# Row gathers of the edge passes taken out of the loops and issued straight from the resident index tables; finer save batches in the attention pass

A Trainium2 kernel in raw Bass, reviewed for correctness before it was run.

## The reference

~~~python
import numpy as np
import jax
import jax.numpy as jnp
def _softmax(x, axis=-1):
    return jax.nn.softmax(x, axis=axis)
def _gelu(x):
    return jax.nn.gelu(x, approximate=True)
def _silu(x):
    return jax.nn.silu(x)
def _sigmoid(x):
    return jax.nn.sigmoid(x)
def _layernorm(x, axis=-1, eps=1e-05):
    m = jnp.mean(x, axis=axis, keepdims=True)
    v = jnp.var(x, axis=axis, keepdims=True)
    return (x - m) / jnp.sqrt(v + eps)
def _scatter_add(tgt, idx, src, axis=0):
    return tgt.at[idx].add(src)
def _segment_sum(src, seg, n):
    return jax.ops.segment_sum(src, seg, n)
kernel_name = 'mk_gnn_preln_d4_gnn_r32_c1ab6c'
def setup_inputs(seed: int=0):
    np.random.seed(seed)
    _w = jnp.asarray
    def _rec_inputs():
        import jax
        import jax.numpy as jnp
        _gk = jax.random.key(seed)
        x = -0.0003713 + 1 * jax.random.normal(jax.random.fold_in(_gk, 1), (3125, 128), jnp.float32)
        _s = jax.random.randint(jax.random.fold_in(_gk, 2), (50000,), 0, 3125, jnp.int32)
        _d = jax.random.randint(jax.random.fold_in(_gk, 3), (50000,), 0, 3125, jnp.int32)
        _loop = jnp.arange(3125, dtype=jnp.int32)
        src = jnp.concatenate([_s, _d, _loop])
        dst = jnp.concatenate([_d, _s, _loop])
        _o = jnp.argsort(dst, stable=True)
        src = src[_o]
        dst = dst[_o]
        edge_type_8 = jax.random.randint(jax.random.fold_in(_gk, 13), (103125,), 0, 8, jnp.int32)
        return (x, src, dst, edge_type_8)
    x, src, dst, edge_type_8 = _rec_inputs()
    def _L0_gnn_setup():
        import jax, jax.numpy as jnp
        import numpy as np
        N_NODES = 3125
        N_EDGES = 50000
        D_IN = 128
        D_OUT = 128
        EPS = 1e-05
        key = jax.random.key(seed)
        ks = jax.random.split(key, 5)
        x = jax.random.normal(ks[0], (N_NODES, D_IN), dtype=jnp.float32)
        edge_index = jax.random.randint(ks[1], (2, N_EDGES), 0, N_NODES, dtype=jnp.int64)
        scale = 1.0 / np.sqrt(D_IN)
        W_root = jax.random.normal(ks[2], (D_IN, D_OUT), dtype=jnp.float32) * scale
        W_rel = jax.random.normal(ks[3], (D_IN, D_OUT), dtype=jnp.float32) * scale
        b_rel = jax.random.normal(ks[4], (D_OUT,), dtype=jnp.float32) * 0.01
        gamma = jnp.ones((D_OUT,), dtype=jnp.float32)
        beta = jnp.zeros((D_OUT,), dtype=jnp.float32)
        return {'x': x, 'edge_index': edge_index, 'W_root': W_root, 'W_rel': W_rel, 'b_rel': b_rel, 'gamma': gamma, 'beta': beta}
    _L0_gnn_all = _L0_gnn_setup()
    _L0_gnn_in = {k: v for k, v in _L0_gnn_all.items() if k in ('W_root', 'W_rel', 'b_rel', 'gamma', 'beta')}
    del _L0_gnn_all
    def _L1_gnn_setup():
        import jax, jax.numpy as jnp
        import numpy as np
        N_NODES = 50000
        N_EDGES = 25000
        D_IN = 128
        D_HID = 128
        key = jax.random.key(seed)
        ks = jax.random.split(key, 9)
        s_in = 1.0 / np.sqrt(D_IN)
        s_hid = 1.0 / np.sqrt(D_HID)
        return {'x': jax.random.normal(ks[0], (N_NODES, D_IN), dtype=jnp.float32), 'W_self0': jax.random.normal(ks[1], (D_HID, D_IN), dtype=jnp.float32) * s_in, 'W_neigh0': jax.random.normal(ks[2], (D_HID, D_IN), dtype=jnp.float32) * s_in, 'b0': jnp.zeros((D_HID,), dtype=jnp.float32), 'W_self1': jax.random.normal(ks[3], (D_HID, D_HID), dtype=jnp.float32) * s_hid, 'W_neigh1': jax.random.normal(ks[4], (D_HID, D_HID), dtype=jnp.float32) * s_hid, 'b1': jnp.zeros((D_HID,), dtype=jnp.float32), 'edge_src': jax.random.randint(ks[5], (N_EDGES,), 0, N_NODES, dtype=jnp.int32), 'edge_dst': jax.random.randint(ks[6], (N_EDGES,), 0, N_NODES, dtype=jnp.int32)}
    _L1_gnn_all = _L1_gnn_setup()
    _L1_gnn_in = {k: v for k, v in _L1_gnn_all.items() if k in ('W_self0', 'W_neigh0', 'b0', 'W_self1', 'W_neigh1', 'b1')}
    del _L1_gnn_all
    def _L2_gnn_setup():
        import jax, jax.numpy as jnp
        import numpy as np
        N, E, DIM, HEADS = (1250, 20000, 128, 8)
        HD = DIM // HEADS
        NEG_SLOPE = 0.2
        key = jax.random.key(seed)
        ks = jax.random.split(key, 10)
        s = 1.0 / np.sqrt(DIM)
        return {'x': jax.random.normal(ks[0], (N, DIM), dtype=jnp.float32), 'edge_index': jax.random.randint(ks[1], (2, E), 0, N, dtype=jnp.int64), 'W_src': jax.random.normal(ks[2], (DIM, DIM), dtype=jnp.float32) * s, 'b_src': jnp.zeros((DIM,), dtype=jnp.float32), 'W_dst': jax.random.normal(ks[3], (DIM, DIM), dtype=jnp.float32) * s, 'b_dst': jnp.zeros((DIM,), dtype=jnp.float32), 'att': jax.random.normal(ks[4], (HEADS, HD), dtype=jnp.float32) * (1.0 / np.sqrt(HD)), 'bias_out': jnp.zeros((DIM,), dtype=jnp.float32), 'ln_gamma': jnp.ones((DIM,), dtype=jnp.float32), 'ln_beta': jnp.zeros((DIM,), dtype=jnp.float32)}
    _L2_gnn_all = _L2_gnn_setup()
    _L2_gnn_in = {k: v for k, v in _L2_gnn_all.items() if k in ('W_src', 'b_src', 'W_dst', 'b_dst', 'att', 'bias_out', 'ln_gamma', 'ln_beta')}
    del _L2_gnn_all
    def _L3_gnn_setup():
        import jax, jax.numpy as jnp
        import numpy as np
        N_ENT = 3125
        def _rgcn_layer(x, W, SW, b, src, dst, rel):
            xt = jnp.einsum('nd,rde->rne', x, W)
            msg = xt[rel, src]
            agg = jax.ops.segment_sum(msg, dst, num_segments=x.shape[0])
            return jax.nn.relu(agg + x @ SW + b)
        key = jax.random.key(seed)
        ks = jax.random.split(key, 8)
        d, R, E = (128, 8, 18750)
        scale = 1.0 / np.sqrt(d)
        return {'entity_emb': jax.random.normal(ks[0], (N_ENT, d), dtype=jnp.float32), 'w1': jax.random.normal(ks[1], (R, d, d), dtype=jnp.float32) * scale, 'sl1': jax.random.normal(ks[2], (d, d), dtype=jnp.float32) * scale, 'b1': jnp.zeros((d,), dtype=jnp.float32), 'w2': jax.random.normal(ks[3], (R, d, d), dtype=jnp.float32) * scale, 'sl2': jax.random.normal(ks[4], (d, d), dtype=jnp.float32) * scale, 'b2': jnp.zeros((d,), dtype=jnp.float32), 'edge_index': jax.random.randint(ks[5], (2, E), 0, N_ENT, dtype=jnp.int64), 'edge_type': jax.random.randint(ks[6], (E,), 0, R, dtype=jnp.int64)}
    _L3_gnn_all = _L3_gnn_setup()
    _L3_gnn_in = {k: v for k, v in _L3_gnn_all.items() if k in ('w1', 'sl1', 'b1', 'w2', 'sl2', 'b2')}
    del _L3_gnn_all
    return {'x': x, 'src': src, 'dst': dst, 'edge_type_8': edge_type_8, 'L0_gnn_W_root': _L0_gnn_in['W_root'], 'L0_gnn_W_rel': _L0_gnn_in['W_rel'], 'L0_gnn_b_rel': _L0_gnn_in['b_rel'], 'L0_gnn_gamma': _L0_gnn_in['gamma'], 'L0_gnn_beta': _L0_gnn_in['beta'], 'L1_gnn_W_self0': _L1_gnn_in['W_self0'], 'L1_gnn_W_neigh0': _L1_gnn_in['W_neigh0'], 'L1_gnn_b0': _L1_gnn_in['b0'], 'L1_gnn_W_self1': _L1_gnn_in['W_self1'], 'L1_gnn_W_neigh1': _L1_gnn_in['W_neigh1'], 'L1_gnn_b1': _L1_gnn_in['b1'], 'L2_gnn_W_src': _L2_gnn_in['W_src'], 'L2_gnn_b_src': _L2_gnn_in['b_src'], 'L2_gnn_W_dst': _L2_gnn_in['W_dst'], 'L2_gnn_b_dst': _L2_gnn_in['b_dst'], 'L2_gnn_att': _L2_gnn_in['att'], 'L2_gnn_bias_out': _L2_gnn_in['bias_out'], 'L2_gnn_ln_gamma': _L2_gnn_in['ln_gamma'], 'L2_gnn_ln_beta': _L2_gnn_in['ln_beta'], 'L3_gnn_w1': _L3_gnn_in['w1'], 'L3_gnn_sl1': _L3_gnn_in['sl1'], 'L3_gnn_b1': _L3_gnn_in['b1'], 'L3_gnn_w2': _L3_gnn_in['w2'], 'L3_gnn_sl2': _L3_gnn_in['sl2'], 'L3_gnn_b2': _L3_gnn_in['b2']}
def reference(x, src, dst, edge_type_8, L0_gnn_W_root, L0_gnn_W_rel, L0_gnn_b_rel, L0_gnn_gamma, L0_gnn_beta, L1_gnn_W_self0, L1_gnn_W_neigh0, L1_gnn_b0, L1_gnn_W_self1, L1_gnn_W_neigh1, L1_gnn_b1, L2_gnn_W_src, L2_gnn_b_src, L2_gnn_W_dst, L2_gnn_b_dst, L2_gnn_att, L2_gnn_bias_out, L2_gnn_ln_gamma, L2_gnn_ln_beta, L3_gnn_w1, L3_gnn_sl1, L3_gnn_b1, L3_gnn_w2, L3_gnn_sl2, L3_gnn_b2):
    import jax
    import jax.numpy as jnp
    def _L0_gnn_ref(x, edge_index, W_root, W_rel, b_rel, gamma, beta):
        import jax, jax.numpy as jnp
        import numpy as np
        N_NODES = 3125
        N_EDGES = 50000
        D_IN = 128
        D_OUT = 128
        EPS = 1e-05
        src = edge_index[0]
        dst = edge_index[1]
        aggr = jax.ops.segment_sum(x[src], dst, num_segments=x.shape[0])
        h = aggr @ W_rel + b_rel + x @ W_root
        mean = jnp.mean(h, axis=0)
        var = jnp.mean(jnp.square(h - mean), axis=0)
        h_norm = (h - mean) * jax.lax.rsqrt(var + EPS) * gamma + beta
        return jax.nn.relu(h_norm)
    def _L1_gnn_ref(x, W_self0, W_neigh0, b0, W_self1, W_neigh1, b1, edge_src, edge_dst):
        import jax, jax.numpy as jnp
        import numpy as np
        N_NODES = 50000
        N_EDGES = 25000
        D_IN = 128
        D_HID = 128
        N = x.shape[0]
        deg = jax.ops.segment_sum(jnp.ones(edge_dst.shape, dtype=x.dtype), edge_dst, num_segments=N)
        inv_deg = (1.0 / jnp.maximum(deg, 1.0))[:, None]
        def sage_conv(h, W_self, W_neigh, b):
            agg = jax.ops.segment_sum(h[edge_src], edge_dst, num_segments=N) * inv_deg
            return h @ W_self.T + agg @ W_neigh.T + b
        h = jax.nn.relu(sage_conv(x, W_self0, W_neigh0, b0))
        h = sage_conv(h, W_self1, W_neigh1, b1)
        return h
    def _L2_gnn_ref(x, edge_index, W_src, b_src, W_dst, b_dst, att, bias_out, ln_gamma, ln_beta):
        import jax, jax.numpy as jnp
        import numpy as np
        N, E, DIM, HEADS = (1250, 20000, 128, 8)
        HD = DIM // HEADS
        NEG_SLOPE = 0.2
        n = x.shape[0]
        loops = jnp.arange(n, dtype=edge_index.dtype)
        src = jnp.concatenate([edge_index[0], loops])
        dst = jnp.concatenate([edge_index[1], loops])
        xs = (x @ W_src + b_src).reshape(n, HEADS, HD)
        xd = (x @ W_dst + b_dst).reshape(n, HEADS, HD)
        e = xs[src] + xd[dst]
        e = jnp.where(e >= 0, e, NEG_SLOPE * e)
        logits = jnp.einsum('ehc,hc->eh', e, att)
        m = jax.ops.segment_max(logits, dst, num_segments=n)
        ex = jnp.exp(logits - m[dst])
        denom = jax.ops.segment_sum(ex, dst, num_segments=n)
        alpha = ex / denom[dst]
        msg = xs[src] * alpha[:, :, None]
        out = jax.ops.segment_sum(msg, dst, num_segments=n)
        out = out.reshape(n, DIM) + bias_out
        h = out + x
        mu = jnp.mean(h, axis=-1, keepdims=True)
        var = jnp.var(h, axis=-1, keepdims=True)
        h = (h - mu) / jnp.sqrt(var + 1e-05) * ln_gamma + ln_beta
        return jax.nn.gelu(h, approximate=False)
    def _L3_gnn_ref(entity_emb, w1, sl1, b1, w2, sl2, b2, edge_index, edge_type):
        import jax, jax.numpy as jnp
        import numpy as np
        N_ENT = 3125
        def _rgcn_layer(x, W, SW, b, src, dst, rel):
            xt = jnp.einsum('nd,rde->rne', x, W)
            msg = xt[rel, src]
            agg = jax.ops.segment_sum(msg, dst, num_segments=x.shape[0])
            return jax.nn.relu(agg + x @ SW + b)
        src, dst = (edge_index[0], edge_index[1])
        x = _rgcn_layer(entity_emb, w1, sl1, b1, src, dst, edge_type)
        x = _rgcn_layer(x, w2, sl2, b2, src, dst, edge_type)
        return x
    edge_index = jnp.stack([src, dst])
    h = jnp.maximum(_layernorm(x, axis=-1), 0.0)
    x = x + _L0_gnn_ref(h, edge_index, L0_gnn_W_root, L0_gnn_W_rel, L0_gnn_b_rel, L0_gnn_gamma, L0_gnn_beta)
    h = jnp.maximum(_layernorm(x, axis=-1), 0.0)
    x = x + _L1_gnn_ref(h, L1_gnn_W_self0, L1_gnn_W_neigh0, L1_gnn_b0, L1_gnn_W_self1, L1_gnn_W_neigh1, L1_gnn_b1, src, dst)
    h = jnp.maximum(_layernorm(x, axis=-1), 0.0)
    x = x + _L2_gnn_ref(h, edge_index, L2_gnn_W_src, L2_gnn_b_src, L2_gnn_W_dst, L2_gnn_b_dst, L2_gnn_att, L2_gnn_bias_out, L2_gnn_ln_gamma, L2_gnn_ln_beta)
    h = jnp.maximum(_layernorm(x, axis=-1), 0.0)
    x = x + _L3_gnn_ref(h, L3_gnn_w1, L3_gnn_sl1, L3_gnn_b1, L3_gnn_w2, L3_gnn_sl2, L3_gnn_b2, edge_index, edge_type_8)
    return x
_drawn_inputs = setup_inputs
def setup_inputs(seed=0):
    import zlib
    import numpy as np
    out = dict(_drawn_inputs(seed))
    spreads = {'L0_gnn_gamma': (1.0, 0.2),
     'L0_gnn_beta': (0.0, 0.1),
     'L1_gnn_b0': (0.0, 0.1),
     'L1_gnn_b1': (0.0, 0.1),
     'L2_gnn_b_src': (0.0, 0.1),
     'L2_gnn_b_dst': (0.0, 2.0),
     'L2_gnn_bias_out': (0.0, 0.1),
     'L2_gnn_ln_gamma': (1.0, 0.2),
     'L2_gnn_ln_beta': (0.0, 0.1),
     'L3_gnn_b1': (0.0, 0.449),
     'L3_gnn_b2': (0.0, 2.0)}
    factors = {'L0_gnn_b_rel': 64.0, 'L2_gnn_W_dst': 26.407}
    for name, (base, spread) in spreads.items():
        noise = np.random.default_rng([zlib.crc32(name.encode()), seed]).standard_normal(out[name].shape)
        drawn = base * np.exp(spread * noise) if base else spread * noise
        out[name] = jnp.asarray(drawn.astype(out[name].dtype))
    for name, factor in factors.items():
        out[name] = (out[name] * factor).astype(out[name].dtype)
    return out
~~~

## The kernel before

This version passed the check below.

Parts that the change does not touch are left out, as marked.

~~~python
from contextlib import ExitStack
import concourse.bass as bass
from concourse import mybir
F32 = mybir.dt.float32
I32 = mybir.dt.int32
ALU = mybir.AluOpType
ACT = mybir.ActivationFunctionType
AX = mybir.AxisListType
ENG = mybir.EngineType
P = 128
N = 3125
E = 103125
NT = -(-N // P)
NP = NT * P
LAST = N - (NT - 1) * P
ET = -(-E // P)
U = 13
IT = ET // U
GROUPS = ((0, 7), (7, U))
BATCHES = ((0, 3), (3, 7), (7, 10), (10, U))
SPAN = ((0, 7), (7, U))
PAIR = 4096
W = PAIR + P
R = 8
HEADS = 8
HD = P // HEADS
NCH = 8
CH = NP // NCH
EPS = 1e-5
BIG = 1e30
LEAD = 4
assert N < PAIR and PAIR * (N + 1) < 1 << 24
assert ET % U == 0 and ET * P >= E and CH * 4 <= 2048
class Lane:
    def __init__(self, eng, sem):
        self.eng, self.sem, self.n = eng, sem, 0
    def after(self, *marks):
        if self.n:
            self.eng.wait_ge(self.sem, self.n)
        for sem, n in marks:
            self.eng.wait_ge(sem, n)
        return self.eng
    def need(self, *marks):
        for sem, n in marks:
            self.eng.wait_ge(sem, n)
        return self.eng
    def did(self, ins):
        ins.then_inc(self.sem, 1)
# ... lines 49 to 61 left out
def build(nc, a, out):
    with ExitStack() as ctx:
        def sem(name):
            return ctx.enter_context(nc.semaphore(name))
        def sb(name, shape, dt=F32):
            return ctx.enter_context(nc.sbuf_tensor(name, shape, dt))
        V = Lane(nc.vector, sem("s_dve"))
        A = Lane(nc.scalar, sem("s_act"))
        T = Lane(nc.tensor, sem("s_pe"))
        G = Lane(nc.gpsimd, sem("s_pool"))
        s_tick = sem("s_tick")
        hot_n, mm_n, add_n = sem("s_onehot"), sem("s_product"), sem("s_added")
        tr_n, trc_n, rl_n, lk_n = sem("s_hotT"), sem("s_hotT_copied"), sem("s_relu"), sem("s_leaky")
        lg_n, lgc_n = sem("s_logits"), sem("s_logits_copied")
        s_idx = [sem(f"s_idx{g}") for g in range(len(GROUPS))]
        s_row = [sem(f"s_row{k}") for k in range(U)]
        s_win = [sem(f"s_win{k}") for k in range(U)]
        s_save = [sem(f"s_save{g}") for g in range(len(GROUPS))]
        s_lgout = sem("s_logits_out")
        s_lp = [sem("s_probA"), sem("s_probB")]
        s_xe = [sem("s_rowsA"), sem("s_rowsB")]
        msg_n, pb_n = sem("s_msg"), sem("s_pbc")
        cnt = {}
        START = 16
        for s in (s_lgout, *s_save, *s_idx, *s_row, *s_win, *s_lp, *s_xe):
            cnt[s] = 0
        for s in (hot_n, mm_n, add_n, tr_n, trc_n, rl_n, lk_n, lg_n, lgc_n, msg_n, pb_n):
            nc.vector.sem_inc(s, START)
            cnt[s] = START
        X = sb("X", [P, NT, P])
        H = sb("H", [P, NT, P])
        HT = sb("HT", [P, NP])
        B1 = sb("B1", [P, NT, P])
        B1T = B1[:, :, :].rearrange("p t d -> p (t d)")
        invdeg = sb("invdeg", [P, NP])
        acc = sb("acc", [P, 2, W])
        buffers = sb("edge_buffers", [P, 4, U, P])
        rows = buffers[:, 0]
        hot = buffers[:, 1]
        win = buffers[:, 2]
        pbc = buffers[:, 3]
        hotT = pbc
        srcs = sb("srcs", [P, ET + U], I32)
        relidx = sb("relidx", [P, ET + U], I32)
        rel = sb("rel", [P, ET + U])
        d0 = sb("d0", [P, ET + U + 1], I32)
        d0two = sb("d0two", [1, ET + U], I32)
        idx = [sb(f"idx{g}", [P, hi - lo], I32) for g, (lo, hi) in enumerate(GROUPS)]
        iota_i = sb("iota_i", [P, P], I32)
        iota = sb("iota", [P, P])
        ident = sb("ident", [P, P])
        ones = sb("ones", [P, P])
        Wt = {n: sb("w_" + n, [P, P]) for n in ("L0_rel", "L0_root", "L1_s0", "L1_n0", "L1_s1", "L1_n1",
                                                "L3_sl1", "L3_sl2")}
        wrel = sb("wrel", [P, R, P])
        bcol = {n: sb("c_" + n, [P, 1]) for n in ("L0_b_rel", "L0_gamma", "L0_beta", "L2_att")}
        bfull = {n: sb("f_" + n, [P, P]) for n in ("L1_b0", "L1_b1", "L3_b1", "L3_b2", "L2_bias_out",
                                                   "L2_ln_gamma", "L2_ln_beta")}
        w_sd = sb("w_sd", [P, 2 * P])
        b_sd = sb("b_sd", [P, 2 * P])
# ... lines 122 to 131 left out
        lst = sb("lst", [P, ET])
        dstr = {n: sb("dstr_" + n, [P, ET], I32) for n in ("own", "prev", "next")}
        car = sb("car", [P, 2 * HEADS])
        cs = sb("cs", [HEADS, 4, P])
        pb = [ctx.enter_context(nc.psum_tensor(f"bank{i}", [P, 512], F32)) for i in range(8)]
        stage = [b[:, 0:R, :] for b in (rows, hot, win, pbc)]
        def dram(name, shape):
            return nc.dram_tensor(name, shape, F32, kind="Internal").ap()
        tabs = [dram(f"tab{i}", [NP, P]) for i in range(3)]
        xs_t, xd_t = dram("xs_t", [NP, P]), dram("xd_t", [W, P])
        rel_t = dram("rel_t", [R * NP, P])
        xs_e = dram("xs_e", [IT, P, U, P])
        lg_e = dram("lg_e", [ET * P, HEADS])
        pr_e = dram("pr_e", [ET * P, HEADS])
# ... lines 146 to 148 left out
        mz = V.did(V.after().memset(X[:, NT - 1, :], 0.0))
        mz2 = V.did(V.after().memset(srcs[:, ET:ET + U], 0))
        V.did(V.after().memset(rel[:, ET:ET + U], 0.0))
        V.did(V.after().memset(relidx[:, ET:ET + U], 0))
# ... lines 153 to 156 left out
        s_x.did(nc.sync.dma_start(X[0:LAST, NT - 1, :], a["x"][(NT - 1) * P:N, :]))
        typ = B1T[:, 0:ET].bitcast(I32)
        dcol = B1T[:, ET:2 * ET].bitcast(I32)
        nc.sync.wait_ge(*d0z)
        s_in.did(nc.sync.dma_start(srcs[:, 0:ET], a["src_col"]))
        s_in.did(nc.sync.dma_start(typ, a["type_col"]))
        s_in.did(nc.sync.dma_start(dcol, a["dst_col"]))
        s_in.did(nc.sync.dma_start(d0[:, 0:ET], a["dst_first"].to_broadcast([P, ET])))
        for n in ("own", "prev", "next"):
            s_par.did(nc.sync.dma_start(dstr[n][:, :], a["dst_" + n]))
        raw = {"L1_s0": a["L1_gnn_W_self0"], "L1_n0": a["L1_gnn_W_neigh0"],
               "L1_s1": a["L1_gnn_W_self1"], "L1_n1": a["L1_gnn_W_neigh1"]}
        wraw = {n: win[:, j, :] for j, n in enumerate(raw)}
        for n, src in raw.items():
            s_par.did(nc.sync.dma_start(wraw[n], src))
# ... lines 172 to 213 left out
        def groups(per_bank=4):
            for g in range(0, NT, per_bank):
                b = 4 + rot[0] % 4
                rot[0] += 1
                yield b, list(range(g, min(g + per_bank, NT)))
        def turn(src_tiles, evac, *marks):
            T.need(*marks)
            for b, tiles in groups():
                T.need(last_evac[b])
                for j, t in enumerate(tiles):
                    m = T.did(nc.tensor.transpose(pb[b][:, j * P:(j + 1) * P], src_tiles(t), ident[:, :]))
                last_evac[b] = evac(pb[b][:, 0:len(tiles) * P], tiles, m)
        def product(terms, evac, *marks, per_bank=4):
            T.need(*marks)
            for b, tiles in groups(per_bank):
                T.need(last_evac[b])
                w = 512 // per_bank
                for j, t in enumerate(tiles):
                    for n, (lhs, rhs) in enumerate(terms):
                        m = nc.tensor.matmul(pb[b][:, j * w:(j + 1) * w], lhs[:, t * P:(t + 1) * P], rhs,
                                             start=(n == 0), stop=(n == len(terms) - 1))
                    m = T.did(m)
                last_evac[b] = evac(pb[b][:, 0:len(tiles) * w], tiles, m)
        def tiles_of(arr, tiles):
            return arr[:, tiles[0]:tiles[-1] + 1, :].rearrange("p t d -> p (t d)")
# ... lines 239 to 245 left out
        def add_to_x(ps, tiles, m):
            V.after(m)
            xv = tiles_of(X, tiles)
            return V.did(nc.vector.tensor_tensor(xv, xv, ps, ALU.add))
        def plus_row(dst, row, then=None):
            def evac(ps, tiles, m):
                V.after(m)
                w = row.shape[1]
                rb = row[:, :].unsqueeze(1).to_broadcast([P, len(tiles), w])
                m = V.did(nc.vector.tensor_tensor(dst[:, tiles[0]:tiles[-1] + 1, :],
                                                  ps.rearrange("p (t d) -> p t d", d=w), rb, ALU.add))
                return then(tiles, m) if then else m
            return evac
        def plus_own(ps, tiles, m):
# ... lines 260 to 262 left out
            return m
        def bc(col):
            return col.unsqueeze(2).to_broadcast([P, NT, P])
        def normalise(src, dst):
            V.did(V.after().tensor_reduce(st["sum"][:, :], src[:, :, :], AX.X, ALU.add))
            V.did(V.after().tensor_scalar(st["mean"][:, :], st["sum"][:, :], 1.0 / P, None, ALU.mult))
            m = V.did(V.after().tensor_tensor(dst[:, :, :], src[:, :, :], bc(st["mean"][:, :]), ALU.subtract))
            m = A.did(A.after(m).activation(B1[:, :, :], dst[:, :, :], ACT.Square))
            V.did(V.after(m).tensor_reduce(st["var"][:, :], B1[:, :, :], AX.X, ALU.add))
            m = V.did(V.after().tensor_scalar(st["var"][:, :], st["var"][:, :], 1.0 / P, EPS, ALU.mult, ALU.add))
            m = A.did(A.after(m).activation(st["sd"][:, :], st["var"][:, :], ACT.Sqrt))
            return V.did(V.after(m).reciprocal(st["rstd"][:, :], st["sd"][:, :]))
        def pre_norm():
            normalise(X, H)
            return V.did(V.after().scalar_tensor_tensor(out=H[:, :, :], in0=H[:, :, :], scalar=0.0,
                                                        in1=bc(st["rstd"][:, :]), op0=ALU.max, op1=ALU.mult))
        s_tab = Dma(sem("s_tab"))
        def write_table(tab, src, mark):
            nc.sync.wait_ge(*mark)
            return s_tab.did(nc.sync.dma_start(tab.rearrange("(t p) d -> p t d", p=P), src[:, :, :]))
        def load_idx(table, g, col, eng=nc.sync):
            lo, hi = GROUPS[g]
            return eng.dma_start(idx[g][:, :], table[:, bass.ds(col + lo, hi - lo)])
        def group_of(k):
            return next(g for g, (lo, hi) in enumerate(GROUPS) if lo <= k < hi)
        def quiet(eng, s, n):
            eng.wait_ge(s, n)
            eng.sem_inc(s_tick, 1)
        def one_hot(k, col):
            return nc.vector.tensor_scalar(hot[:, k, :], iota[:, :], rel[:, bass.ds(col, 1)], None, ALU.is_equal)
        def first_hots():
            for k in range(LEAD):
                one_hot(k, k).then_inc(hot_n, 1)
        def clear_acc(n):
            ins = V.after().memset(acc[:, 0:n, 0:NP + P], 0.0)
            ins.then_inc(add_n, 1)
            cnt[add_n] += 1
        def first_nodes(eng, tile):
            pairs = d0two[0:1, bass.ds(tile, (U + 1) // 2, step=2)]
            _, two = nc.values_load_multi_w_load_instructions(pairs, engines=(eng,), min_val=0,
                                                              max_val=N * (PAIR + 1))
            return [v for w in two for v in (w % PAIR, w // PAIR)]
        def add_window(k, i, first, base, mmbase, n):
            nc.vector.wait_ge(mm_n, mmbase + i * U + (k + 1))
            nc.vector.wait_ge(add_n, base + i * U + k)
            av = acc[:, 0:n, bass.ds(first, P)]
            pv = pb[k % 4][:, 0:n * P].rearrange("p (a w) -> p a w", a=n)
            nc.vector.tensor_tensor(av, av, pv, ALU.add).then_inc(add_n, 1)
        def bank_free(k, i, base):
            nc.tensor.wait_ge(add_n, base + i * U + (k - 3 if k else 0))
        def first_idx(table, *marks):
            for m in marks:
                nc.sync.wait_ge(*m)
            nc.sync.wait_ge(mm_n, cnt[mm_n])
            for g in range(len(GROUPS)):
                nc.sync.wait_ge(s_idx[g], cnt[s_idx[g]])
                load_idx(table, g, 0).then_inc(s_idx[g], 16)
                cnt[s_idx[g]] += 16
        def edge_sum(table, index, ready, with_degree=False, beside=None):
            n = 2 if with_degree else 1
            clear_acc(n)
            first_idx(index, tabled)
            nc.gpsimd.wait_ge(*ready)
            V.after()
            first_hots()
            if beside:
                beside()
            base = {s: cnt[s] for s in (hot_n, mm_n, add_n, *s_idx, *s_row)}
            with nc.Fori(0, IT, engines=(ENG.SP, ENG.Pool, ENG.PE, ENG.DVE)) as i:
                for g, (lo, hi) in enumerate(GROUPS):
                    quiet(nc.sync, mm_n, base[mm_n] + i * U + hi)
                    load_idx(index, g, i * U + U).then_inc(s_idx[g], 16)
                for k in range(U):
                    g = group_of(k)
                    c = k - GROUPS[g][0]
                    if c == 0:
                        quiet(nc.gpsimd, s_idx[g], base[s_idx[g]] + i * 16)
                    nc.gpsimd.indirect_dma_start(
                        rows[:, k, :], None, table[:, :],
                        bass.IndirectOffsetOnAxis(ap=idx[g][:, c:c + 1], axis=0)).then_inc(s_row[k], 16)
                first = first_nodes(ENG.DVE, i * U)
                for k in range(U):
                    nc.tensor.wait_ge(hot_n, base[hot_n] + i * U + (k + 1))
                    bank_free(k, i, base[add_n])
                    nc.tensor.wait_ge(s_row[k], base[s_row[k]] + i * 16 + 16)
                    m = nc.tensor.matmul(pb[k % 4][:, 0:P], rows[:, k, :], hot[:, k, :], start=True, stop=True)
                    if with_degree:
                        m = nc.tensor.matmul(pb[k % 4][:, P:2 * P], ones[:, :], hot[:, k, :], start=True, stop=True)
                    m.then_inc(mm_n, 1)
                    one_hot((k + LEAD) % U, i * U + (k + LEAD)).then_inc(hot_n, 1)
                    add_window(k, i, first[k], base[add_n], base[mm_n], n)
            cnt[hot_n] += ET + LEAD
            cnt[mm_n] += ET
            cnt[add_n] += ET
            for s in s_idx + s_row:
                cnt[s] += 16 * IT
            V.need((add_n, cnt[add_n]), (hot_n, cnt[hot_n]))
            return (add_n, cnt[add_n])
        AT = acc[:, 0, 0:NP]
        DG = acc[:, 1, 0:NP]
        V.need(s_x.now())
        h = pre_norm()
        tab = write_table(tabs[0], H, h)
        turn(lambda t: H[:, t, :], to(HT, cols_of), h)
        summed = edge_sum(tabs[0], srcs, tab, with_degree=True)
        for c in range(NCH):
            b = 4 + c % 4
# ... lines 370 to 377 left out
        V.did(V.after(A.now()).tensor_reduce(bn["sum"][:, :], uT, AX.X, ALU.add))
        V.did(V.after().tensor_scalar(bn["mean"][:, :], bn["sum"][:, :], 1.0 / N, None, ALU.mult))
        m = V.did(V.after().tensor_scalar(B1T[:, :], B1T[:, :], bn["mean"][:, 0:1], None, ALU.subtract))
        m = A.did(A.after(m, T.now()).activation(HT[:, 0:N], uT, ACT.Square))
        V.did(V.after(m).tensor_reduce(bn["ss"][:, :], HT[:, 0:N], AX.X, ALU.add))
# ... lines 383 to 390 left out
        A.need(T.now())
        tab = write_table(tabs[1], H, h)
        turn(lambda t: H[:, t, :], to(HT, cols_of), h)
        def own1():
            product([(HT, Wt["L1_s0"][:, :])], plus_row(B1, bfull["L1_b0"]), A.now())
            V.did(V.after().tensor_scalar(invdeg[:, :], DG, 1.0, None, ALU.max))
            V.did(V.after().reciprocal(invdeg[:, :], invdeg[:, :]))
        edge_sum(tabs[1], srcs, tab, beside=own1)
        m = V.did(V.after().tensor_tensor(AT, AT, invdeg[:, :], ALU.mult))
        V.need(tab)
        product([(AT, Wt["L1_n0"][:, :])], plus_own, m)
        tab = write_table(tabs[2], H, A.now())
        A.need(T.now())
        turn(lambda t: H[:, t, :], to(HT, cols_of), A.now())
        V.need(T.now())
        def own2():
            product([(HT, Wt["L1_s1"][:, :])], add_to_x, A.now())
            V.did(V.after().tensor_tensor(X[:, :, :], X[:, :, :],
                                          bfull["L1_b1"][:, :].unsqueeze(1).to_broadcast([P, NT, P]), ALU.add))
        edge_sum(tabs[2], srcs, tab, beside=own2)
        m = V.did(V.after().tensor_tensor(AT, AT, invdeg[:, :], ALU.mult))
        product([(AT, Wt["L1_n1"][:, :])], add_to_x, m)
        V.need(tab)
        h = pre_norm()
        A.need(T.now())
# ... lines 416 to 419 left out
        nc.sync.wait_ge(*V.now())
        s_tab.did(nc.sync.dma_start(xs_t.rearrange("(t p) d -> p t d", p=P), both[:, :, 0:P]))
        t2 = s_tab.did(nc.sync.dma_start(xd_t[0:NP, :].rearrange("(t p) d -> p t d", p=P), both[:, :, P:2 * P]))
        for q, s in enumerate((*s_save, s_lgout)):
            lo, hi = q * P // (len(s_save) + 1), (q + 1) * P // (len(s_save) + 1)
            nc.sync.dma_start(xd_t[NP + lo:NP + hi, :], ones[lo:hi, :]).then_inc(s, 16)
            cnt[s] += 16
            nc.sync.wait_ge(s, cnt[s])
        tab = s_tab.now()
        TS = [k % 2 for k in range(U - 1)] + [2]
        TB = [(0, 1, 5)[s] for s in TS]
        EB = [(2, 3, 6)[s] for s in TS]
        def load_window(k, tile):
            first = nc.sync.value_load(d0[0:1, bass.ds(tile, 1)], min_val=0, max_val=N)
            return nc.sync.dma_start(win[:, k, :], xd_t[bass.ds(first, P), :])
        first_idx(srcs, tab)
        nc.gpsimd.wait_ge(*tab)
        nc.tensor.wait_ge(*A.now())
        with nc.allow_non_contiguous_dma(reason="window rows"):
            for k in range(U):
                load_window(k, k).then_inc(s_win[k], 16)
                cnt[s_win[k]] += 16
        V.after()
        first_hots()
        V.did(V.after(T.now()).tensor_tensor(H[:, :, :], H[:, :, :],
                                             bfull["L2_bias_out"][:, :].unsqueeze(1).to_broadcast([P, NT, P]), ALU.add))
        base = dict(cnt)
        A.after()
        def turn_hot(k):
            nc.tensor.transpose(pb[TB[k]][:, 0:P], hot[:, k, :], ident[:, :]).then_inc(tr_n, 1)
        def copy_hot(k):
            nc.scalar.activation(hotT[:, k, :], pb[TB[k]][:, 0:P], ACT.Copy).then_inc(trc_n, 1)
        for k in (0, 1):
            nc.tensor.wait_ge(hot_n, base[hot_n] + k + 1)
            turn_hot(k)
        nc.scalar.wait_ge(tr_n, base[tr_n] + 1)
        copy_hot(0)
        with nc.Fori(0, IT, engines=(ENG.SP, ENG.Pool, ENG.PE, ENG.DVE, ENG.Activation)) as i:
            n0 = i * U
            first = first_nodes(ENG.SP, n0 + U)
            for lo, hi in BATCHES:
                quiet(nc.sync, mm_n, base[mm_n] + n0 + hi)
                for g in range(len(GROUPS)):
                    if hi == GROUPS[g][1]:
                        load_idx(srcs, g, n0 + U).then_inc(s_idx[g], 16)
                for k in range(lo, hi):
                    nc.sync.dma_start(win[:, k, :], xd_t[bass.ds(first[k], P), :]).then_inc(s_win[k], 16)
            quiet(nc.sync, lgc_n, base[lgc_n] + i + 1)
            nc.sync.dma_start(lg_e.rearrange("(t p) h -> p t h", p=P)[:, bass.ds(n0, U), :],
                              lgs[:, :].rearrange("p (k h) -> p k h", k=U)).then_inc(s_lgout, 16)
            for k in range(U):
                g = group_of(k)
                c = k - GROUPS[g][0]
                if c == 0:
                    quiet(nc.gpsimd, s_idx[g], base[s_idx[g]] + i * 16)
                    quiet(nc.gpsimd, s_save[g], base[s_save[g]] + i * 16)
                nc.gpsimd.indirect_dma_start(
                    rows[:, k, :], None, xs_t[:, :],
                    bass.IndirectOffsetOnAxis(ap=idx[g][:, c:c + 1], axis=0)).then_inc(s_row[k], 16)
            def logits(j):
                nc.tensor.wait_ge(lk_n, base[lk_n] + n0 + (j + 1))
                nc.tensor.matmul(pb[4][:, j * HEADS:(j + 1) * HEADS], lk[:, TS[j], :], attm[:, :],
                                 start=True, stop=True).then_inc(lg_n, 1)
            for k in range(U):
                nc.tensor.wait_ge(hot_n, base[hot_n] + n0 + (k + 3))
                nc.tensor.wait_ge(trc_n, base[trc_n] + n0 + (k + 1))
                turn_hot((k + 2) % U)
                nc.scalar.wait_ge(tr_n, base[tr_n] + n0 + (k + 2))
                copy_hot((k + 1) % U)
                nc.tensor.wait_ge(s_win[k], base[s_win[k]] + i * 16)
                nc.tensor.wait_ge(lk_n, base[lk_n] + n0 + (k - 1))
                nc.tensor.matmul(pb[EB[k]][:, 0:P], win[:, k, :], hotT[:, k, :], start=True, stop=False)
                nc.tensor.wait_ge(s_row[k], base[s_row[k]] + i * 16 + 16)
                nc.tensor.matmul(pb[EB[k]][:, 0:P], rows[:, k, :], ident[:, :], start=False,
                                 stop=True).then_inc(mm_n, 1)
                nc.scalar.wait_ge(mm_n, base[mm_n] + n0 + (k + 1))
                nc.scalar.wait_ge(lk_n, base[lk_n] + n0 + (k - 1))
                nc.scalar.activation(rl[:, TS[k], :], pb[EB[k]][:, 0:P], ACT.Relu, scale=0.8).then_inc(rl_n, 1)
                g = group_of(k)
                lo, hi = GROUPS[g]
                if k == hi - 1:
                    nc.scalar.dma_start(xs_e[bass.ds(i, 1), :, lo:hi, :].rearrange("i p k d -> (i p) (k d)"),
                                        rows[:, lo:hi, :].rearrange("p k d -> p (k d)")).then_inc(s_save[g], 16)
                nc.vector.wait_ge(tr_n, base[tr_n] + n0 + (k + 1))
                one_hot((k + LEAD) % U, n0 + (k + LEAD)).then_inc(hot_n, 1)
                nc.vector.wait_ge(rl_n, base[rl_n] + n0 + (k + 1))
                nc.vector.wait_ge(lg_n, base[lg_n] + n0 + (k - 1 if k > 1 else 0))
                nc.vector.scalar_tensor_tensor(out=lk[:, TS[k], :], in0=pb[EB[k]][:, 0:P], scalar=0.2,
                                               in1=rl[:, TS[k], :], op0=ALU.mult, op1=ALU.add).then_inc(lk_n, 1)
                if k == 2:
                    nc.tensor.wait_ge(lgc_n, base[lgc_n] + i)
                if k > 1:
                    logits(k - 2)
            logits(U - 2)
            logits(U - 1)
            nc.scalar.wait_ge(lg_n, base[lg_n] + n0 + U)
            nc.scalar.wait_ge(s_lgout, base[s_lgout] + i * 16)
            nc.scalar.activation(lgs[:, :], pb[4][:, 0:U * HEADS], ACT.Copy).then_inc(lgc_n, 1)
        for s in (mm_n, trc_n, rl_n, lk_n, lg_n):
            cnt[s] += ET
        cnt[hot_n] += ET + LEAD
        cnt[tr_n] += ET + 2
        cnt[trc_n] += 1
        cnt[lgc_n] += IT
        for s in (*s_idx, *s_row, *s_win, *s_save, s_lgout):
            cnt[s] += 16 * IT
        s_b = Dma(sem("s_softmax"))
        nc.sync.wait_ge(s_lgout, cnt[s_lgout])
        lgin = s_b.did(nc.sync.dma_start(lg[:, :, :], lg_e.rearrange("(p t) h -> p t h", p=P)))
        l2 = buffers[:, :, :, :].rearrange("p a k d -> p (a k d)")[:, 0:ET * HEADS].rearrange("p (t h) -> p t h", h=HEADS)
        nc.sync.wait_ge(lg_n, cnt[lg_n])
        for s in (*s_save, *s_win):
            nc.sync.wait_ge(s, cnt[s])
        nc.sync.wait_ge(hot_n, cnt[hot_n])
        s_again = Dma(sem("s_logits_again"))
        again = s_again.did(nc.sync.dma_start(l2, lg_e.rearrange("(p t) h -> p t h", p=P)))
        sm = acc[:, :, :].rearrange("p a w -> p (a w)")[:, 0:ET * HEADS].rearrange("p (t h) -> p t h", h=HEADS)
        fl = [B1T[:, 0:ET], B1T[:, ET:2 * ET]]
        def scan(v, f, heads, backward):
            turned = slice(None, None, -1) if backward else slice(None)
            fs = f[:, turned]
            for vs in [v[:, turned, h] for h in range(HEADS)] if heads else [v[:, turned]]:
# ... lines 542 to 563 left out
        V.need(t2)
        V.did(V.after().tensor_scalar(fl[0], fst[:, :], -BIG, None, ALU.mult))
        V.did(V.after(lgin).tensor_scalar(fl[1], lst[:, :], -BIG, None, ALU.mult))
        lv = lg[:, :, :]
        scan(lv, fl[0], True, False)
# ... lines 569 to 571 left out
        scanned = V.now()
        m = V.did(V.after(again).tensor_tensor(lv, l2, lv, ALU.subtract))
        nc.gpsimd.wait_ge(*scanned)
        nc.gpsimd.memset(acc[:, :, 0:NP + P], 0.0).then_inc(add_n, 1)
        cnt[add_n] += 1
        m = A.did(A.after(m).activation(lv, lv, ACT.Exp))
        m = V.did(V.after(m).scalar_tensor_tensor(out=lv, in0=lst[:, :].unsqueeze(2).to_broadcast([P, ET, HEADS]),
                                                  scalar=1.0, in1=lv, op0=ALU.add, op1=ALU.mult))
        nc.sync.wait_ge(*m)
        s_b.did(nc.sync.dma_start(pr_e.rearrange("(p t) h -> p t h", p=P), lv))
        probs = s_b.now()
        nc.sync.wait_ge(*probs)
        for g in range(len(GROUPS)):
            nc.sync.wait_ge(s_save[g], cnt[s_save[g]])
        nc.sync.wait_ge(lk_n, cnt[lk_n])
        nc.sync.wait_ge(mm_n, cnt[mm_n])
        for k in range(U):
            nc.gpsimd.wait_ge(s_win[k], cnt[s_win[k]])
        def load_edges(g, it):
            lo, hi = SPAN[g]
            nc.sync.dma_start(rows[:, lo:hi, :].rearrange("p k d -> p (k d)"),
                              xs_e[bass.ds(it, 1), :, lo:hi, :].rearrange("i p k d -> (i p) (k d)")
                              ).then_inc(s_xe[g], 16)
            nc.sync.dma_start(prob[:, lo:hi, :],
                              pr_e.rearrange("(t p) h -> p t h", p=P)[:, bass.ds(it * U + lo, hi - lo), :]
                              ).then_inc(s_lp[g], 16)
        for g in (0, 1):
            load_edges(g, 0)
            cnt[s_xe[g]] += 16
            cnt[s_lp[g]] += 16
        V.after()
        first_hots()
        base = dict(cnt)
        def attend(i, load_next):
            for g in (0, 1):
                lo, hi = SPAN[g]
                w = hi - lo
                quiet(nc.gpsimd, s_xe[g], base[s_xe[g]] + i * 16)
                quiet(nc.gpsimd, s_lp[g], base[s_lp[g]] + i * 16)
                quiet(nc.gpsimd, mm_n, base[mm_n] + i * U + (hi - U))
                pg = prob[:, lo:hi, :].rearrange("p k h -> p (k h)").unsqueeze(2).to_broadcast([P, w * HEADS, HD])
                nc.gpsimd.tensor_tensor(win[:, lo:hi, :].rearrange("p k (h c) -> p (k h) c", c=HD),
                                        rows[:, lo:hi, :].rearrange("p k (h c) -> p (k h) c", c=HD),
                                        pg, ALU.mult).then_inc(msg_n, 1)
                if load_next:
                    quiet(nc.sync, msg_n, base[msg_n] + i * 2 + (g + 1))
                    quiet(nc.sync, pb_n, base[pb_n] + i * 2 + (g + 1))
                    load_edges(g, i + 1)
            first = first_nodes(ENG.DVE, i * U)
            for k in range(U):
                if k in (0, 3):
                    ga = int(k > 0)
                    lo, hi = SPAN[ga]
                    pg = prob[:, lo:hi, :].rearrange("p k h -> p (k h)").unsqueeze(2).to_broadcast(
                        [P, (hi - lo) * HEADS, HD])
                    nc.scalar.wait_ge(s_lp[ga], base[s_lp[ga]] + i * 16)
                    nc.scalar.wait_ge(mm_n, base[mm_n] + i * U + (hi - U))
                    nc.scalar.activation(pbc[:, lo:hi, :].rearrange("p k (h c) -> p (k h) c", c=HD), pg,
                                         ACT.Copy).then_inc(pb_n, 1)
                nc.tensor.wait_ge(hot_n, base[hot_n] + i * U + (k + 1))
                bank_free(k, i, base[add_n])
                if k in (0, SPAN[1][0]):
                    g = int(k > 0)
# ... lines 635 to 637 left out
                nc.tensor.matmul(pb[k % 4][:, P:2 * P], pbc[:, k, :], hot[:, k, :], start=True,
                                 stop=True).then_inc(mm_n, 1)
                one_hot((k + LEAD) % U, i * U + (k + LEAD)).then_inc(hot_n, 1)
                add_window(k, i, first[k], base[add_n], base[mm_n], 2)
        with nc.Fori(0, IT - 1, engines=(ENG.SP, ENG.Pool, ENG.PE, ENG.DVE, ENG.Activation)) as i:
            attend(i, True)
        attend(IT - 1, False)
        cnt[hot_n] += ET + LEAD
        cnt[mm_n] += ET
        cnt[add_n] += ET
        cnt[msg_n] += 2 * IT
        cnt[pb_n] += 2 * IT
        for g in (0, 1):
            cnt[s_xe[g]] += 16 * (IT - 1)
            cnt[s_lp[g]] += 16 * (IT - 1)
        V.need((add_n, cnt[add_n]), (hot_n, cnt[hot_n]), (pb_n, cnt[pb_n]), (msg_n, cnt[msg_n]))
        rden = st["sd8"]
        done = (add_n, cnt[add_n])
        def to_rden(ps, tiles, m):
            V.after(m)
# ... lines 658 to 682 left out
        turn(lambda t: H[:, t, :], to(HT, cols_of), h)
        s_rt = [Dma(sem(f"s_rtab{j}")) for j in range(len(stage))]
        wload = s_par.now()
        def relation_tables(*marks):
            T.need(*marks)
            for t in range(NT):
                sl = t % len(stage)
                for half in (0, 1):
                    b = 4 + 2 * (t % 2) + half
# ... lines 692 to 706 left out
            for s in s_rt[1:]:
                nc.gpsimd.wait_ge(*s.now())
            V.need(s_rt[1].now())
            return s_rt[0].now()
        V.need((hot_n, cnt[hot_n]))
        ready = relation_tables(A.now(), s_par.now())
        wused = T.now()
# ... lines 714 to 720 left out
        turn(lambda t: H[:, t, :], to(HT, cols_of), A.now())
        A.need((mm_n, cnt[mm_n]))
        V.need((mm_n, cnt[mm_n]), T.now())
        ready = relation_tables(A.now(), w2)
        m = edge_sum(rel_t, relidx, ready, beside=own_into_b1("L3_sl2", "L3_b2"))
        def relu_to_x(ps, tiles, m):
            V.after(m)
            b1, xv = tiles_of(B1, tiles), tiles_of(X, tiles)
            m = V.did(nc.vector.tensor_tensor(b1, ps, b1, ALU.add))
            V.did(V.after().scalar_tensor_tensor(out=xv, in0=b1, scalar=0.0, in1=xv, op0=ALU.max, op1=ALU.add))
            return m
        turn(lambda t: AT[:, t * P:(t + 1) * P], relu_to_x, m)
        nc.sync.wait_ge(*V.now())
        s_out = Dma(sem("s_out"))
        s_out.did(nc.sync.dma_start(out[0:(NT - 1) * P, :].rearrange("(t p) d -> p t d", p=P), X[:, 0:NT - 1, :]))
        s_out.did(nc.sync.dma_start(out[(NT - 1) * P:N, :], X[0:LAST, NT - 1, :]))
        nc.sync.wait_ge(*s_out.now())
        for g in range(len(GROUPS)):
            nc.sync.wait_ge(s_idx[g], cnt[s_idx[g]])
def kernel(**inputs):
    import numpy as np
    import concourse.bacc as bacc
    from concourse.bass_utils import run_bass_kernel_spmd
    pad = ET * P - E
    src, dst, typ = (np.ascontiguousarray(inputs[n]) for n in ("src", "dst", "edge_type_8"))
    src = np.concatenate([src, np.zeros(pad, src.dtype)])
    typ = np.concatenate([typ, np.zeros(pad, typ.dtype)])
    dst = np.concatenate([dst, np.full(pad, N, dst.dtype)])
    end = np.full(1, -1, dst.dtype)
    arrays = {
        "src_col": src.reshape(ET, P).T, "type_col": typ.reshape(ET, P).T, "dst_col": dst.reshape(ET, P).T,
        "dst_first": dst[::P][None, :], "dst_own": dst.reshape(P, ET),
        "dst_prev": np.concatenate([end, dst[:-1]]).reshape(P, ET),
        "dst_next": np.concatenate([dst[1:], end]).reshape(P, ET),
# ... lines 755 to 760 left out
    aps = {n: nc.dram_tensor("in_" + n, v.shape, mybir.dt.from_np(v.dtype), kind="ExternalInput").ap()
           for n, v in arrays.items()}
    out = nc.dram_tensor("out", (N, P), F32, kind="ExternalOutput").ap()
# ... lines 764 to 767 left out
~~~

## The change

Each edge pass gathers one 128-edge tile of source rows per step. Previously the Sync queue first copied a few index columns into small `idx` tiles inside the hardware loop. Now the Pool queue is fully unrolled over all `ET` tiles and reads its offset column directly from `srcs` or `relidx`. This removes the `idx` tiles, their semaphores and two engines from the plain edge loops, and lets each row slot be refilled as soon as its own product is done. In the attention pass the saves of gathered rows follow the four `BATCHES`, so slots free up in smaller pieces.

~~~diff
--- before.py
+++ after.py
@@ -15,9 +15,8 @@
 LAST = N - (NT - 1) * P
 ET = -(-E // P)
 U = 13
 IT = ET // U
-GROUPS = ((0, 7), (7, U))
 BATCHES = ((0, 3), (3, 7), (7, 10), (10, U))
 SPAN = ((0, 7), (7, U))
 PAIR = 4096
 W = PAIR + P
@@ -72,19 +71,18 @@
         s_tick = sem("s_tick")
         hot_n, mm_n, add_n = sem("s_onehot"), sem("s_product"), sem("s_added")
         tr_n, trc_n, rl_n, lk_n = sem("s_hotT"), sem("s_hotT_copied"), sem("s_relu"), sem("s_leaky")
         lg_n, lgc_n = sem("s_logits"), sem("s_logits_copied")
-        s_idx = [sem(f"s_idx{g}") for g in range(len(GROUPS))]
         s_row = [sem(f"s_row{k}") for k in range(U)]
         s_win = [sem(f"s_win{k}") for k in range(U)]
-        s_save = [sem(f"s_save{g}") for g in range(len(GROUPS))]
+        s_save = [sem(f"s_save{g}") for g in range(len(BATCHES))]
         s_lgout = sem("s_logits_out")
         s_lp = [sem("s_probA"), sem("s_probB")]
         s_xe = [sem("s_rowsA"), sem("s_rowsB")]
         msg_n, pb_n = sem("s_msg"), sem("s_pbc")
         cnt = {}
         START = 16
-        for s in (s_lgout, *s_save, *s_idx, *s_row, *s_win, *s_lp, *s_xe):
+        for s in (s_lgout, *s_save, *s_row, *s_win, *s_lp, *s_xe):
             cnt[s] = 0
         for s in (hot_n, mm_n, add_n, tr_n, trc_n, rl_n, lk_n, lg_n, lgc_n, msg_n, pb_n):
             nc.vector.sem_inc(s, START)
             cnt[s] = START
@@ -105,9 +103,8 @@
         relidx = sb("relidx", [P, ET + U], I32)
         rel = sb("rel", [P, ET + U])
         d0 = sb("d0", [P, ET + U + 1], I32)
         d0two = sb("d0two", [1, ET + U], I32)
-        idx = [sb(f"idx{g}", [P, hi - lo], I32) for g, (lo, hi) in enumerate(GROUPS)]
         iota_i = sb("iota_i", [P, P], I32)
         iota = sb("iota", [P, P])
         ident = sb("ident", [P, P])
         ones = sb("ones", [P, P])
@@ -279,13 +276,10 @@
         s_tab = Dma(sem("s_tab"))
         def write_table(tab, src, mark):
             nc.sync.wait_ge(*mark)
             return s_tab.did(nc.sync.dma_start(tab.rearrange("(t p) d -> p t d", p=P), src[:, :, :]))
-        def load_idx(table, g, col, eng=nc.sync):
-            lo, hi = GROUPS[g]
-            return eng.dma_start(idx[g][:, :], table[:, bass.ds(col + lo, hi - lo)])
-        def group_of(k):
-            return next(g for g, (lo, hi) in enumerate(GROUPS) if lo <= k < hi)
+        def batch_of(k):
+            return next(b for b, (lo, hi) in enumerate(BATCHES) if lo <= k < hi)
         def quiet(eng, s, n):
             eng.wait_ge(s, n)
             eng.sem_inc(s_tick, 1)
         def one_hot(k, col):
@@ -309,38 +303,29 @@
             pv = pb[k % 4][:, 0:n * P].rearrange("p (a w) -> p a w", a=n)
             nc.vector.tensor_tensor(av, av, pv, ALU.add).then_inc(add_n, 1)
         def bank_free(k, i, base):
             nc.tensor.wait_ge(add_n, base + i * U + (k - 3 if k else 0))
-        def first_idx(table, *marks):
-            for m in marks:
-                nc.sync.wait_ge(*m)
-            nc.sync.wait_ge(mm_n, cnt[mm_n])
-            for g in range(len(GROUPS)):
-                nc.sync.wait_ge(s_idx[g], cnt[s_idx[g]])
-                load_idx(table, g, 0).then_inc(s_idx[g], 16)
-                cnt[s_idx[g]] += 16
+        def gather_rows(table, index):
+            for t in range(ET):
+                k = t % U
+                if t >= U:
+                    nc.gpsimd.wait_ge(mm_n, cnt[mm_n] + t - U + 1)
+                nc.gpsimd.indirect_dma_start(
+                    rows[:, k, :], None, table[:, :],
+                    bass.IndirectOffsetOnAxis(ap=index[:, t:t + 1], axis=0)).then_inc(s_row[k], 16)
         def edge_sum(table, index, ready, with_degree=False, beside=None):
             n = 2 if with_degree else 1
             clear_acc(n)
-            first_idx(index, tabled)
+            nc.gpsimd.wait_ge(*tabled)
             nc.gpsimd.wait_ge(*ready)
+            nc.gpsimd.wait_ge(mm_n, cnt[mm_n])
+            gather_rows(table, index)
             V.after()
             first_hots()
             if beside:
                 beside()
-            base = {s: cnt[s] for s in (hot_n, mm_n, add_n, *s_idx, *s_row)}
-            with nc.Fori(0, IT, engines=(ENG.SP, ENG.Pool, ENG.PE, ENG.DVE)) as i:
-                for g, (lo, hi) in enumerate(GROUPS):
-                    quiet(nc.sync, mm_n, base[mm_n] + i * U + hi)
-                    load_idx(index, g, i * U + U).then_inc(s_idx[g], 16)
-                for k in range(U):
-                    g = group_of(k)
-                    c = k - GROUPS[g][0]
-                    if c == 0:
-                        quiet(nc.gpsimd, s_idx[g], base[s_idx[g]] + i * 16)
-                    nc.gpsimd.indirect_dma_start(
-                        rows[:, k, :], None, table[:, :],
-                        bass.IndirectOffsetOnAxis(ap=idx[g][:, c:c + 1], axis=0)).then_inc(s_row[k], 16)
+            base = {s: cnt[s] for s in (hot_n, mm_n, add_n, *s_row)}
+            with nc.Fori(0, IT, engines=(ENG.PE, ENG.DVE)) as i:
                 first = first_nodes(ENG.DVE, i * U)
                 for k in range(U):
                     nc.tensor.wait_ge(hot_n, base[hot_n] + i * U + (k + 1))
                     bank_free(k, i, base[add_n])
@@ -353,9 +338,9 @@
                     add_window(k, i, first[k], base[add_n], base[mm_n], n)
             cnt[hot_n] += ET + LEAD
             cnt[mm_n] += ET
             cnt[add_n] += ET
-            for s in s_idx + s_row:
+            for s in s_row:
                 cnt[s] += 16 * IT
             V.need((add_n, cnt[add_n]), (hot_n, cnt[hot_n]))
             return (add_n, cnt[add_n])
         AT = acc[:, 0, 0:NP]
@@ -431,10 +416,12 @@
         EB = [(2, 3, 6)[s] for s in TS]
         def load_window(k, tile):
             first = nc.sync.value_load(d0[0:1, bass.ds(tile, 1)], min_val=0, max_val=N)
             return nc.sync.dma_start(win[:, k, :], xd_t[bass.ds(first, P), :])
-        first_idx(srcs, tab)
         nc.gpsimd.wait_ge(*tab)
+        nc.sync.wait_ge(*tab)
+        nc.sync.wait_ge(mm_n, cnt[mm_n])
+        nc.gpsimd.wait_ge(mm_n, cnt[mm_n])
         nc.tensor.wait_ge(*A.now())
         with nc.allow_non_contiguous_dma(reason="window rows"):
             for k in range(U):
                 load_window(k, k).then_inc(s_win[k], 16)
@@ -453,30 +440,26 @@
             nc.tensor.wait_ge(hot_n, base[hot_n] + k + 1)
             turn_hot(k)
         nc.scalar.wait_ge(tr_n, base[tr_n] + 1)
         copy_hot(0)
-        with nc.Fori(0, IT, engines=(ENG.SP, ENG.Pool, ENG.PE, ENG.DVE, ENG.Activation)) as i:
+        for t in range(ET):
+            k = t % U
+            b = batch_of(k)
+            if t >= U and k == BATCHES[b][0]:
+                nc.gpsimd.wait_ge(s_save[b], cnt[s_save[b]] + (t // U) * 16)
+            nc.gpsimd.indirect_dma_start(
+                rows[:, k, :], None, xs_t[:, :],
+                bass.IndirectOffsetOnAxis(ap=srcs[:, t:t + 1], axis=0)).then_inc(s_row[k], 16)
+        with nc.Fori(0, IT, engines=(ENG.SP, ENG.PE, ENG.DVE, ENG.Activation)) as i:
             n0 = i * U
             first = first_nodes(ENG.SP, n0 + U)
             for lo, hi in BATCHES:
                 quiet(nc.sync, mm_n, base[mm_n] + n0 + hi)
-                for g in range(len(GROUPS)):
-                    if hi == GROUPS[g][1]:
-                        load_idx(srcs, g, n0 + U).then_inc(s_idx[g], 16)
                 for k in range(lo, hi):
                     nc.sync.dma_start(win[:, k, :], xd_t[bass.ds(first[k], P), :]).then_inc(s_win[k], 16)
             quiet(nc.sync, lgc_n, base[lgc_n] + i + 1)
             nc.sync.dma_start(lg_e.rearrange("(t p) h -> p t h", p=P)[:, bass.ds(n0, U), :],
                               lgs[:, :].rearrange("p (k h) -> p k h", k=U)).then_inc(s_lgout, 16)
-            for k in range(U):
-                g = group_of(k)
-                c = k - GROUPS[g][0]
-                if c == 0:
-                    quiet(nc.gpsimd, s_idx[g], base[s_idx[g]] + i * 16)
-                    quiet(nc.gpsimd, s_save[g], base[s_save[g]] + i * 16)
-                nc.gpsimd.indirect_dma_start(
-                    rows[:, k, :], None, xs_t[:, :],
-                    bass.IndirectOffsetOnAxis(ap=idx[g][:, c:c + 1], axis=0)).then_inc(s_row[k], 16)
             def logits(j):
                 nc.tensor.wait_ge(lk_n, base[lk_n] + n0 + (j + 1))
                 nc.tensor.matmul(pb[4][:, j * HEADS:(j + 1) * HEADS], lk[:, TS[j], :], attm[:, :],
                                  start=True, stop=True).then_inc(lg_n, 1)
@@ -494,10 +477,10 @@
                                  stop=True).then_inc(mm_n, 1)
                 nc.scalar.wait_ge(mm_n, base[mm_n] + n0 + (k + 1))
                 nc.scalar.wait_ge(lk_n, base[lk_n] + n0 + (k - 1))
                 nc.scalar.activation(rl[:, TS[k], :], pb[EB[k]][:, 0:P], ACT.Relu, scale=0.8).then_inc(rl_n, 1)
-                g = group_of(k)
-                lo, hi = GROUPS[g]
+                g = batch_of(k)
+                lo, hi = BATCHES[g]
                 if k == hi - 1:
                     nc.scalar.dma_start(xs_e[bass.ds(i, 1), :, lo:hi, :].rearrange("i p k d -> (i p) (k d)"),
                                         rows[:, lo:hi, :].rearrange("p k d -> p (k d)")).then_inc(s_save[g], 16)
                 nc.vector.wait_ge(tr_n, base[tr_n] + n0 + (k + 1))
@@ -520,9 +503,9 @@
         cnt[hot_n] += ET + LEAD
         cnt[tr_n] += ET + 2
         cnt[trc_n] += 1
         cnt[lgc_n] += IT
-        for s in (*s_idx, *s_row, *s_win, *s_save, s_lgout):
+        for s in (*s_row, *s_win, *s_save, s_lgout):
             cnt[s] += 16 * IT
         s_b = Dma(sem("s_softmax"))
         nc.sync.wait_ge(s_lgout, cnt[s_lgout])
         lgin = s_b.did(nc.sync.dma_start(lg[:, :, :], lg_e.rearrange("(p t) h -> p t h", p=P)))
@@ -580,9 +563,9 @@
         nc.sync.wait_ge(*m)
         s_b.did(nc.sync.dma_start(pr_e.rearrange("(p t) h -> p t h", p=P), lv))
         probs = s_b.now()
         nc.sync.wait_ge(*probs)
-        for g in range(len(GROUPS)):
+        for g in range(len(BATCHES)):
             nc.sync.wait_ge(s_save[g], cnt[s_save[g]])
         nc.sync.wait_ge(lk_n, cnt[lk_n])
         nc.sync.wait_ge(mm_n, cnt[mm_n])
         for k in range(U):
@@ -734,10 +717,8 @@
         s_out = Dma(sem("s_out"))
         s_out.did(nc.sync.dma_start(out[0:(NT - 1) * P, :].rearrange("(t p) d -> p t d", p=P), X[:, 0:NT - 1, :]))
         s_out.did(nc.sync.dma_start(out[(NT - 1) * P:N, :], X[0:LAST, NT - 1, :]))
         nc.sync.wait_ge(*s_out.now())
-        for g in range(len(GROUPS)):
-            nc.sync.wait_ge(s_idx[g], cnt[s_idx[g]])
 def kernel(**inputs):
     import numpy as np
     import concourse.bacc as bacc
     from concourse.bass_utils import run_bass_kernel_spmd
~~~

## The check

The check is the build for the chip, then a run in the instruction-level simulator with its race detector on. The run must end, and the outputs must be finite and agree with the reference within bounds. The ways it can end:

A. it passes
B. a data race: two accesses to the same memory (SBUF, PSUM or DRAM) that nothing orders, a PSUM bank conflict among them
C. a semaphore race: a wait that different increments can meet, or an increment or clear that is not ordered with a wait and can change what the wait sees
D. deadlock or hang: instructions wait on each other for ever, whether the build finds the cycle, the simulator stops, or the run times out
E. NaN or inf turns up in an output or on the way
F. wrong values: finite, but they differ from the reference by more than the check allows
G. a read of memory that was never written or still holds another tile's data, or an access out of bounds
H. the build refuses the kernel: no space, an operand or instruction that the hardware rules do not allow, or a check of the builder such as low-precision accumulation
I. the chip stops the program with an error

## The review, before the run

The constants are ET = 806, U = 13, IT = 62, and 62·13 = 806. The unrolled stream therefore issues exactly 62 gathers per slot, which matches `cnt[s] += 16 * IT`.

**Row slots in `edge_sum`.** Pool writes `rows[:, k, :]` and PE reads it.
- Gather t ≥ 13 waits `cnt[mm_n] + t - U + 1`, which is the product of tile t−13, the last reader of that slot. For t = 13 the wait is base+1, and for t = 805 it is base+793.
- `cnt[mm_n]` does not move between `gather_rows` and `base`, because `beside` does not touch it.
- That product itself waited for `s_row[k]`, so two gathers never share a row semaphore in flight.
- The first 13 gathers wait for `mm_n` at the full earlier count.
- Before the relation passes, `rows` is also `stage[0]`. Pool waits on `s_rt[1:]`, and `ready` is `s_rt[0]`.
- After `attend`, the full `mm_n` count implies that the Pool multiplies reading `rows` have ended, since PE consumed their output in `win`.

**Index reads.** Pool now reads `srcs` and `relidx` itself, after `tabled`. It also waits on `ready`. In the first pass that is the table write issued after `h`, which follows all earlier Vector work. No shown line rewrites these tables. The offset is one strided column, as with `idx[g][:, c:c + 1]`.

**Sync without the old waits.** Sync no longer waits for `tabled` or for the products of each plain pass.
- It still reads `d0` and `d0two` in the attention pass, after `nc.sync.wait_ge(*V.now())`, which follows the table computation.
- The `win` loads keep the explicit `tab` and `mm_n` waits.
- Table writes wait on their marks.
- The second relation pass is held by `A.need((mm_n, cnt[mm_n]))` and the matching `V.need`.

**Attention pass.** The save of batch b is issued by ACT at k = hi−1, after ACT waited for that tile's product, so PE is finished with the batch.
- A gather in trip j waits at the batch's first slot for `cnt[s_save[b]] + (t // U) * 16`, meaning j saves have completed. Later slots of the batch follow in Pool order.
- `cnt` is read before the loop's additions and already contains the 16 from the padding write.
- Sync waits for each padding write before it loads the windows. ACT's first save follows through `s_win`, PE and `mm_n`, so the increments on `s_save` have one order.
- The padding split over five semaphores gives edges 0, 25, 51, 76, 102 and 128, with no gap.
- Both later drains cover all four: `for s in (*s_save, *s_win)` and the loop over `BATCHES`.

**Deadlock.** Pool's 806 gathers precede `beside` in the text, so Pool work inside `beside` would block PE.
- `own1` and `own2` use PE and Vector only. `own_into_b1` is not shown, but its product and row addition need no Pool.
- In the attention pass, batch b of trip j+1 depends only on trip j's save of b, whose gathers are already issued.
- At most 13 gathers are outstanding, as before.

**Loop engines.** The plain body now issues only on PE and DVE. The attention body has no Pool instruction left, and its engine list drops Pool. The old plain loops already ran without ACT, so loops over a subset of engines are accepted.

**Resources and numerics.** Two index semaphores go and two save semaphores come. SBUF use falls. The gathers' static wait values stay below 16 + 7·806 = 5658, in the range already used. There are 4836 unrolled gathers, which cost instruction stream length but execute the same work. The arithmetic and its order are unchanged, and no new buffer is read before it is written.

**Least trust.** The attention gathers deserve the least trust, because they rest on a save semaphore alone, with no direct wait on PE. The chain from product to ACT wait to save completion closes that. Next come the hidden body of `own_into_b1` and the size of the unrolled Pool stream.

Chances: A 0.86, B 0.04, C 0.02, D 0.03, E 0.005, F 0.01, G 0.01, H 0.02, I 0.005.

Forecast: A.

## The result

The version passed the check. It also gave the right result on a Trainium2 chip.

## Which parts matter

Each of these was run through the same check:

- the change without its part at lines 19 to 79 (from `GROUPS = ((0, 7), (7, U))`) of the kernel before: was refused by the build ("IndexError: list index out of range /   line 747, in kernel: build(nc, aps, out) /   line 450, in build: nc.gpsimd.wait_ge(s_save[b], cnt[s_save[b]] + (t // U) * 16)")

## Why

The version passed, and the printed code shows an order for each place discussed below.

**Row slots in the plain passes.** Pool fills `rows[:, k, :]` and PE reads it. A refill waits on `nc.gpsimd.wait_ge(mm_n, cnt[mm_n] + t - U + 1)`.
- `cnt[mm_n]` is read before the pass adds `ET`, so gather 13 needs one product of this pass and gather 805 needs 793. Each is the product that last read the slot.
- The first 13 gathers wait for the full earlier count.
- With `t - U` instead, gather t would be released by product t−14 while product t−13 could still be reading the slot. That would be a data race (not run).

**Row semaphores.** `s_row[k]` counts one gather at a time. The product that releases a refill had itself waited for the previous fill. A pass issues 62 gathers per slot, which matches `cnt[s] += 16 * IT`.

**Slots in the attention pass.** Here a slot has two readers, PE and the save DMA.
- A refill waits at the first slot of its batch for `cnt[s_save[b]] + (t // U) * 16`. The other slots of that batch follow in Pool order.
- ACT issues the save at `if k == hi - 1:`, after it waited for that tile's product. A finished save therefore also means that PE is done with the whole batch.
- The 16 from the padding write is already in `cnt`, so trip j asks for exactly j saves.
- Asking for one save fewer would let a gather overwrite rows that are still being copied out (not run).

**Save semaphores and batches.** The refill loop indexes `s_save` by batch, so the list needs one entry per batch.
- The run that kept the old lines 19 to 79 shows this. `s_save` stayed at `len(GROUPS)`, which is 2, and the build stopped with "IndexError: list index out of range" at that wait.
- By count, batches 0 and 1 are reached at t = 13 and 16, and index 2 is first asked for at t = 20.
- The padding writes and both drains run over the whole list. The five padding parts have edges 0, 25, 51, 76, 102 and 128 and leave no gap.

**Index tables.** Pool now reads `srcs` and `relidx` itself after `nc.gpsimd.wait_ge(*tabled)`, and t stays within 0 to 805. The old loop prefetched one trip too many. The new one does not, so the final `s_idx` waits could go.

**No cycle.** Pool's gathers come first in the code, then `beside`, then the loop on PE and DVE. The gathers wait for products of that loop. The first 13 gathers need nothing from this pass, and each later gather t waits for product t−13, which PE issues before product t, the one that waits for gather t. The shown bodies of `own1` and `own2` contain no Pool work.

**Not settled.** The only part left out in a run failed at build, so no run tests an individual wait. Some may be redundant: the `mm_n` wait before the first gathers may already follow from `ready` or `tab`. The bodies of `own_into_b1` and of part of `attend` are among the omitted lines. No timing is shown, so whether the unrolled stream is faster is open.

## On a chip

The version also gave the right result on a Trainium2 chip, so the long unrolled Pool stream builds, loads and ends there. One right result does not sample every timing of a refill against a read; that rests on the waits in the code and on the Trainium skill's DMA page, which states that the data has landed once the full completion increment has arrived. Speed on the chip is open, since no time is shown.

## The review in hindsight

The forecast of A was right. Two counts decided it. One tied gather t to product t−13 through `cnt[mm_n] + t - U + 1`. The other tied trip j to j saves, with the padding write's 16 already in `cnt`. Naming the attention gathers as least trusted was sound, because their refills have no direct wait on PE, and the chain from product through ACT to the save was followed to its end.

One small gap remains. The review noted "two save semaphores come" under resources and said that the drains cover all four. It did not say that the refill loop's `s_save[b]` makes the list's length a build requirement. The run with the old declarations kept showed exactly that dependence. It did not affect the forecast.

## What to carry to other kernels

When a change splits work into finer batches, find every list indexed by batch number and check its length against the new split; here one list left at the old length stopped the build. When transfers are moved out of a loop and unrolled, recompute each refill's wait as "the last reader of this slot" for the first refill and the last one. Where a slot has a second reader that is a DMA, wait for that DMA's full completion count, and check that its issue already waits for the first reader's completion.
